# A change to a kernel

A Trainium2 kernel in Tile for eight cores. Each change is traced through the code before it is run; then its result is given, and at the end why.

## The inputs

From the reference program:

~~~python
kernel_name = 'mk_sandwich_d1_jaxref_r8_e17496'
~~~

The reference program's inputs, by name, type and shape, before any split over the cores:

~~~text
L0_attn_x: bfloat16 [8, 256, 128]
L0_attn_w_in: bfloat16 [384, 128]
L0_attn_b_in: bfloat16 [384]
L0_attn_w_out: bfloat16 [128, 128]
L0_attn_b_out: bfloat16 [128]
L0_ffn_centroid: bfloat16 [8, 128]
L0_ffn_Wg: bfloat16 [8, 128, 342]
L0_ffn_bg: bfloat16 [8, 342]
L0_ffn_W1: bfloat16 [8, 128, 342]
L0_ffn_b1: bfloat16 [8, 342]
L0_ffn_W2: bfloat16 [8, 342, 128]
L0_ffn_b2: bfloat16 [8, 128]
~~~

## The kernel

This version passes the check below.

~~~python
import concourse.bass as bass
from concourse import mybir
from concourse.masks import make_identity
F32 = mybir.dt.float32
BF16 = mybir.dt.bfloat16
ALU = mybir.AluOpType
ACT = mybir.ActivationFunctionType
B, L, D = 8, 256, 128
NE, H = 8, 342
NC3, HC = 3, 114
EPS = 1e-5
FILL_A, FILL_B = 12, 2
def input_shard_spec():
    return {"L0_attn_x": (("core_a", "core_b", "hbm"), None, None)}
def kernel(tc, ins, outs):
    nc = tc.nc
    out = outs[0]
    with (
        tc.sbuf_pool(name="const", bufs=1) as cp,
        tc.sbuf_pool(name="work", bufs=2) as wp,
        tc.psum_pool(name="pgu", bufs=5) as pgu,
        tc.psum_pool(name="py", bufs=1) as py,
    ):
        mine = cp.tile([128, 2, D], BF16, name="mine")
        every = cp.tile([128, B, 2 * D], BF16, name="every")
        with tc.manual_schedule():
            compute(tc, ins, cp, wp, pgu, py, mine)
        with tc.collective(replica_groups=[list(range(8))], shared_outs=[every[:]], sems=1) as coll:
            (recv,) = coll.sems
            coll.remote_dma_broadcast_einops(every[:], mine[:].rearrange("p j d -> p (j d)"), remote_sem=recv, repeat="R p f -> S p R f")
            coll.wait_inc(recv, 16, acquire=[every[:]])
        nc.sync.dma_start(out=out[:, :, :].rearrange("b (p j) d -> p b (j d)", j=2), in_=every[:])
def compute(tc, ins, cp, wp, pgu, py, mine):
    nc = tc.nc
    x_d = ins["L0_attn_x"]
    w_in, b_in = ins["L0_attn_w_in"], ins["L0_attn_b_in"]
    w_out, b_out = ins["L0_attn_w_out"], ins["L0_attn_b_out"]
    cen_d = ins["L0_ffn_centroid"]
    wg_d, bg_d = ins["L0_ffn_Wg"], ins["L0_ffn_bg"]
    w1_d, b1_d = ins["L0_ffn_W1"], ins["L0_ffn_b1"]
    w2_d, b2_d = ins["L0_ffn_W2"], ins["L0_ffn_b2"]
    V, S, P, G = nc.vector, nc.scalar, nc.tensor, nc.gpsimd
    RNG = range(2)
    def const(shape, dt, name):
        return cp.tile(shape, dt, name=name)
    x = const([128, 2, D], BF16, "x")
    wo = const([128, D], BF16, "wo")
    wv = const([128, D], BF16, "wv")
    bv = const([128, 1], BF16, "bv")
    bo = const([128, 1], BF16, "bo")
    wv_src = w_in[:, :].rearrange("(h s) i -> h s i", s=24)
    nc.sync.dma_start(out=wo[:], in_=w_out[:, :])
    nc.sync.dma_start(out=wv[:], in_=wv_src[:, 16:24, :])
    nc.sync.dma_start(out=x[:], in_=x_d[0].rearrange("(p j) d -> p j d", j=2))
    nc.sync.dma_start(out=bv[:], in_=b_in[:].rearrange("(h s) -> h s", s=24)[:, 16:24])
    nc.sync.dma_start(out=bo[:], in_=b_out[:].rearrange("(p o) -> p o", o=1))
    wg = const([128, NE, H], BF16, "wg")
    w1 = const([128, NE, H], BF16, "w1")
    w2 = const([HC + 1, NE, NC3, D], BF16, "w2")
    for e in range(0, NE, 2):
        nc.sync.dma_start(out=wg[:, e:e + 2, :], in_=wg_d[e:e + 2].rearrange("e d h -> d e h"))
        nc.sync.dma_start(out=w1[:, e:e + 2, :], in_=w1_d[e:e + 2].rearrange("e d h -> d e h"))
        nc.sync.dma_start(out=w2[:HC, e:e + 2], in_=w2_d[e:e + 2].rearrange("e (p c) d -> p e c d", c=NC3))
    idf = const([128, 128], F32, "idf")
    make_identity(nc, idf[:])
    cen = const([NE, D], BF16, "cen")
    bgn = const([NE, H], BF16, "bgn")
    b1n = const([NE, H], BF16, "b1n")
    G.dma_start(out=bgn[:], in_=bg_d[:, :])
    G.dma_start(out=b1n[:], in_=b1_d[:, :])
    G.dma_start(out=cen[:], in_=cen_d[:, :])
    G.dma_start(out=w2[HC:HC + 1, :, 0, :], in_=b2_d[:, :].rearrange("(o e) d -> o e d", o=1))
    iota_i = const([128, NE], mybir.dt.int32, "iota_i")
    G.iota(iota_i[:], [[1, NE]], base=0, channel_multiplier=0)
    half = const([128, 4], F32, "half")
    G.memset(half[:], 0.5)
    quart = const([128, 128], F32, "quart")
    G.memset(quart[:], 0.25)
    iota_f = const([128, NE], F32, "iota_f")
    G.tensor_copy(iota_f[:], iota_i[:])
    junk = const([128, 512], BF16, "junk")
    V.memset(junk[:], 0.0)
    eps = const([128, 1], F32, "eps")
    V.memset(eps[:], EPS)
    warm = const([128, 1], F32, "warm")
    S.activation(warm[:], eps[:], ACT.Sqrt)
    hb = [[const([HC + (c == 0), 2, D], BF16, f"hb{i}{c}") for c in range(NC3)] for i in RNG]
    for i in RNG:
        V.memset(hb[i][0][96:HC + 1], 1.0)
    cb = const([128, 128], BF16, "cb")
    V.tensor_scalar(cb[:], idf[:], 1.0 / D, None, ALU.subtract)
    idb = const([128, 128], BF16, "idb")
    V.tensor_copy(idb[:], idf[:])
    def bank():
        return pgu.tile([128, 512], F32, name="gu")
    def ybank(name):
        return py.tile([128, 512], F32, name=name)
    pb, wps, pq, p1w, pz0, pz1 = [bank() for _ in range(5)] + [ybank("ya")]
    pw = p1w[:, :256].bitcast(BF16)
    prt = pz1[:, 256:272]
    p1, pq, pb, pz0, pz1 = [t[:, :D] for t in (p1w, pq, pb, pz0, pz1)]
    pz = [pz0, pz1]
    def fill(n, cols):
        for _ in range(n):
            P.matmul(wps[:, :cols], junk[:, :128], junk[:, :cols], start=True, stop=True)
    fill(4, 512)
    P.matmul(p1, wo[:], cb[:], start=True, stop=True)
    p1h = const([128, D], BF16, "p1h")
    p1l = const([128, D], BF16, "p1l")
    S.copy(p1h[:], p1)
    wsum = const([128, 1], F32, "wsum")
    wjunk = const([128, D], F32, "wjunk")
    S.activation(wjunk[:], wv[:], ACT.Copy, accum_out=wsum[:])
    V.tensor_tensor(p1l[:], p1, p1h[:], ALU.subtract)
    pxt = ybank("yx")[:, :192].bitcast(BF16).rearrange("p (a d) -> p a d", d=D)
    xt = const([128, 2, D], BF16, "xt")
    xst = const([128, 2, 6], F32, "xst")
    mv1 = const([128, 2, 2], F32, "mv1")
    sd1 = const([128, 2], F32, "sd1")
    r1 = const([128, 2], F32, "r1")
    xc = const([128, 2, D], F32, "xc")
    mh = const([128, 1], BF16, "mh")
    ml = const([128, 1], BF16, "ml")
    V.tensor_scalar(mh[:], wsum[:], -1.0 / D, None, ALU.mult)
    V.bn_stats(xst[:, 0, :], x[:, 0, :])
    V.scalar_tensor_tensor(ml[:], wsum[:], -1.0 / D, mh[:], ALU.mult, ALU.subtract)
    V.bn_stats(xst[:, 1, :], x[:, 1, :])
    for j in RNG:
        V.bn_aggr(mv1[:, j, :], xst[:, j, :])
    def bcast(col):
        return col[:, 0:1].to_broadcast([128, 128])
    P.matmul(pq, wv[:], p1h[:], start=True, stop=False)
    for j in RNG:
        P.transpose(pxt[:, j, :], x[:, j, :], idb[:])
    S.copy(xt[:], pxt[:, 0:2, :])
    P.matmul(pq, wv[:], p1l[:], start=False, stop=False)
    P.matmul(pq, bcast(mh), p1h[:], start=False, stop=False)
    P.matmul(pq, bcast(mh), p1l[:], start=False, stop=False)
    P.matmul(pq, bcast(ml), p1h[:], start=False, stop=True)
    qh = const([128, D], BF16, "qh")
    ql = const([128, D], BF16, "ql")
    S.copy(qh[:], pq)
    S.activation(sd1[:], mv1[:, :, 1], ACT.Sqrt, bias=eps[:, 0:1])
    V.tensor_tensor(ql[:], pq, qh[:], ALU.subtract)
    V.reciprocal(r1[:], sd1[:])
    V.tensor_scalar(xc[:, 0, :], x[:, 0, :], mv1[:, 0, 0:1], None, ALU.subtract)
    P.matmul(pb, bcast(bv), p1h[:], start=True, stop=False)
    P.matmul(pb, bcast(bv), p1l[:], start=False, stop=False)
    P.matmul(pb, bcast(bo), cb[:], start=False, stop=True)
    bc = const([128, D], F32, "bc")
    S.copy(bc[:], pb)
    for j in RNG:
        P.matmul(pz[j], xt[:, j, :], qh[:], start=True, stop=False)
    for j in RNG:
        P.matmul(pz[j], xt[:, j, :], ql[:], start=False, stop=True)
    V.tensor_scalar(xc[:, 1, :], x[:, 1, :], mv1[:, 1, 0:1], None, ALU.subtract)
    y = const([128, 2, D], F32, "y")
    sq = const([128, 2, D], F32, "sq")
    v2 = const([128, 2], F32, "v2")
    e3 = const([128, 2], F32, "e3")
    sd2 = const([128, 2], F32, "sd2")
    r2 = const([128, 2], F32, "r2")
    x1 = const([128, 2, D], F32, "x1")
    w = const([128, 2, D], F32, "w")
    v3 = const([128, 2], F32, "v3")
    sd3 = const([128, 2], F32, "sd3")
    r3 = const([128, 2], F32, "r3")
    st = const([128, 2, 6], F32, "st")
    mv = const([128, 2, 2], F32, "mv")
    xs = const([128, 2, D], BF16, "xs")
    wh = const([128, 2, D], BF16, "wh")
    wl = const([128, 2, D], BF16, "wl")
    xsT = const([128, 2, D], BF16, "xsT")
    wT = const([128, 4, D], BF16, "wT")
    ct = const([128, NE], BF16, "ct")
    csq = const([128, NE], F32, "csq")
    bp = const([HC, 2, NC3, NE], F32, "bp")
    rr = const([128, 2], F32, "rr")
    s2 = const([128, 2], F32, "s2")
    pc2 = pq[:, :NE]
    cs = const([128, 2, NE], F32, "cs")
    fill(FILL_A - 6, 256)
    P.transpose(pxt[:, 2, :NE], cen[:], idb[:NE, :NE])
    for k, bn in enumerate((bgn, b1n)):
        for c in range(NC3):
            o = NE * (1 + k * NC3 + c)
            P.transpose(pxt[:HC, 2, o:o + NE], bn[:, c::NC3], idb[:NE, :NE])
    fill(5, 256)
    for j in RNG:
        V.scalar_tensor_tensor(y[:, j, :], pz[j], r1[:, j:j + 1], bc[:], ALU.mult, ALU.add)
    S.activation(sq[:, 0, :], y[:, 0, :], ACT.Square, scale=D ** -0.5, accum_out=v2[:, 0:1])
    S.activation(sd2[:, 0:1], v2[:, 0:1], ACT.Sqrt, bias=eps[:, 0:1])
    V.bn_stats(st[:, 0, :], y[:, 1, :])
    V.bn_aggr(mv[:, 0, :], st[:, 0, :])
    S.activation(sd2[:, 1:2], mv[:, 0, 1:2], ACT.Sqrt, bias=eps[:, 0:1])
    V.scalar_tensor_tensor(w[:, 0, :], xc[:, 0, :], sd2[:, 0:1], y[:, 0, :], ALU.mult, ALU.add)
    V.tensor_scalar(e3[:, 0:1], v2[:, 0:1], EPS, EPS, ALU.add, ALU.mult)
    V.tensor_scalar(e3[:, 1:2], mv[:, 0, 1:2], EPS, EPS, ALU.add, ALU.mult)
    V.scalar_tensor_tensor(w[:, 1, :], xc[:, 1, :], sd2[:, 1:2], y[:, 1, :], ALU.mult, ALU.add)
    S.activation(sq[:, 0, :], w[:, 0, :], ACT.Square, scale=D ** -0.5, accum_out=v3[:, 0:1])
    S.activation(sd3[:, 0:1], v3[:, 0:1], ACT.Sqrt, bias=e3[:, 0:1])
    for j in RNG:
        G.tensor_copy(wh[:, j, :], w[:, j, :])
        G.tensor_tensor(wl[:, j, :], w[:, j, :], wh[:, j, :], ALU.subtract)
    V.bn_stats(st[:, 1, :], w[:, 1, :])
    V.reciprocal(r3[:, 0:1], sd3[:, 0:1])
    V.bn_aggr(mv[:, 1, :], st[:, 1, :])
    V.tensor_scalar(xs[:, 0, :], w[:, 0, :], r3[:, 0:1], None, ALU.mult)
    S.activation(sd3[:, 1:2], mv[:, 1, 1:2], ACT.Sqrt, bias=e3[:, 1:2])
    tl = const([128, 1], F32, "tl")
    S.activation(tl[:], sd3[:, 1:2], ACT.Silu)
    V.tensor_scalar(ct[:], pxt[:, 2, :NE], -2.0, None, ALU.mult)
    V.tensor_tensor(csq[:], ct[:], ct[:], ALU.mult)
    V.reciprocal(r3[:, 1:2], sd3[:, 1:2])
    V.tensor_scalar(xs[:, 1, :], w[:, 1, :], r3[:, 1:2], None, ALU.mult)
    V.tensor_copy(bp[:].rearrange("p k c e -> p (k c e)"), pxt[:HC, 2, NE:7 * NE])
    pxs = ybank("yb")[:, :128].bitcast(BF16).rearrange("p (a d) -> p a d", d=D)
    for j in RNG:
        P.transpose(pxs[:, j, :], xs[:, j, :], idb[:])
        P.transpose(pw[:, 2 * j * D:(2 * j + 1) * D], wh[:, j, :], idb[:])
        fill(FILL_B, 128)
    for j in RNG:
        P.transpose(pw[:, (2 * j + 1) * D:(2 * j + 2) * D], wl[:, j, :], idb[:])
    P.matmul(pc2, quart[:], csq[:], start=True, stop=True)
    V.tensor_copy(xsT[:], pxs)
    V.tensor_copy(wT[:].rearrange("p a b -> p (a b)"), pw)
    V.reciprocal(r2[:], sd2[:])
    G.tensor_copy(v3[:, 1:2], mv[:, 1, 1:2])
    G.tensor_tensor(rr[:], r3[:], r3[:], ALU.mult)
    G.tensor_tensor(s2[:], v3[:], rr[:], ALU.mult)
    G.tensor_scalar(s2[:], s2[:], float(D), None, ALU.mult)
    for j in RNG:
        S.activation(cs[:, j, :], pc2, ACT.Identity, bias=s2[:, j:j + 1])
    xsTf = xsT[:].rearrange("p a b -> p (a b)")
    def gate_up(e, between=None):
        banks = [bank()[:HC] for _ in range(NC3)]
        for c in range(NC3):
            P.matmul(banks[c][:, :256], wg[:, e, c::NC3], xsTf, start=True, stop=True)
            P.matmul(banks[c][:, 256:], w1[:, e, c::NC3], xsTf, start=True, stop=True)
            if between:
                between(c)
        return banks
    def glu(e, banks, between=None):
        hs = []
        for c in range(NC3):
            s = wp.tile([HC, 256], BF16, name=f"s{c}")
            S.activation(s[:], banks[c][:, :256], ACT.Silu, bias=bp[:, 0, c, e:e + 1])
            h = hb[e % 2][c]
            V.scalar_tensor_tensor(h[:HC].rearrange("p a b -> p (a b)"), banks[c][:, 256:], bp[:, 1, c, e:e + 1], s[:],
                                   ALU.add, ALU.mult)
            hs.append(h)
            if between:
                between(c)
        return hs
    def down(e, hs):
        ye = [ybank("yx")] * 2 if e == 0 else [ybank("ya"), ybank("yb")]
        ye = [ye[j][:, j * D:(j + 1) * D] for j in RNG]
        for j in RNG:
            for c in range(NC3):
                P.matmul(ye[j], hs[c][:, j, :], w2[:HC + (c == 0), e, c, :], start=(c == 0), stop=(c == NC3 - 1))
        return ye
    we = const([128, 2, NE], F32, "we")
    acc = [const([128, D], F32, f"acc{j}") for j in RNG]
    def gather(e, ye, eng):
        for j in RNG:
            on_dve = e == NE - 1 or (e > 0 and j == 1)
            if on_dve != (eng is V):
                continue
            if on_dve:
                V.scalar_tensor_tensor(acc[j][:], ye[j], we[:, j, e:e + 1], acc[j][:], ALU.mult, ALU.add)
            elif e == 0:
                S.activation(acc[j][:], ye[j], ACT.Copy, scale=we[:, j, e:e + 1])
            else:
                t = wp.tile([128, D], F32, name=f"t{j}")
                S.activation(t[:], ye[j], ACT.Copy, scale=we[:, j, e:e + 1])
                G.tensor_tensor(acc[j][:], acc[j][:], t[:], ALU.add)
    def logits(c):
        if c == 1:
            for j in RNG:
                P.matmul(prt[:, 8 * j:8 * j + 8], wT[:, 2 * j, :], ct[:], start=True, stop=False)
                P.matmul(prt[:, 8 * j:8 * j + 8], wT[:, 2 * j + 1, :], ct[:], start=False, stop=True)
    g0 = gate_up(0, logits)
    g1 = gate_up(1)
    S16 = [128, 2, NE]
    d2 = const(S16, F32, "d2")
    top = const([128, 2, 8], F32, "top")
    idx = const([128, 2, 8], mybir.dt.uint32, "idx")
    idxf = const([128, 2, 2], F32, "idxf")
    dist = const([128, 2, 2], F32, "dist")
    df = const([128, 2], F32, "df")
    th = const([128, 2], F32, "th")
    w0 = const([128, 2], F32, "w0")
    msk = const([128, 2, 2, NE], F32, "msk")
    for j in RNG:
        V.scalar_tensor_tensor(d2[:, j, :], prt[:, 8 * j:8 * j + 8], r3[:, j:j + 1], cs[:, j, :], ALU.mult, ALU.add)
    def route_a(c):
        if c == 0:
            V.tensor_scalar(d2[:], d2[:], 1e-12, None, ALU.max)
            for j in RNG:
                V.max(top[:, j, :], d2[:, j, :])
            G.tensor_tensor(dist[:], top[:, :, 0:2], half[:].rearrange("p (a b) -> p a b", a=2), ALU.pow)
            G.tensor_tensor(df[:], dist[:, :, 0], dist[:, :, 1], ALU.subtract)
            for j in RNG:
                G.tensor_scalar(x1[:, j, :], w[:, j, :], r2[:, j:j + 1], mv1[:, j, 0:1], ALU.mult, ALU.add)
        elif c == 1:
            for j in RNG:
                V.max_index(idx[:, j, :], top[:, j, :], d2[:, j, :])
            V.tensor_copy(idxf[:], idx[:, :, 0:2])
        else:
            for k in RNG:
                V.tensor_tensor(msk[:, k], iota_f[:].unsqueeze(1).to_broadcast(S16), idxf[:, :, k:k + 1].to_broadcast(S16), ALU.is_equal)
    def route_b(c):
        if c == 0:
            V.tensor_tensor(msk[:, 0], msk[:, 0], msk[:, 1], ALU.subtract)
        elif c == 1:
            S.activation(th[:], df[:], ACT.Tanh, scale=0.5)
        else:
            V.tensor_scalar(w0[:], th[:], 0.5, 0.5, ALU.mult, ALU.add)
    hs = glu(0, g0, route_a)
    for e in range(NE):
        ye = down(e, hs)
        if e == 0:
            ye_first = ye
        if e + 2 < NE:
            g2 = gate_up(e + 2)
        def mid(c, e=e, ye=ye):
            if e == 0:
                route_b(c)
            elif e == 1 and c == 0:
                V.tensor_tensor(we[:], we[:], msk[:, 1], ALU.add)
                gather(0, ye_first, S)
            elif e > 0 and c == 1:
                gather(e, ye, V)
        if e + 1 < NE:
            if e == 1:
                V.tensor_tensor(we[:], msk[:, 0], w0[:].unsqueeze(2).to_broadcast(S16), ALU.mult)
            hs = glu(e + 1, g1, mid)
            if e > 0:
                gather(e, ye, S)
        g1 = g2
    ye_prev = ye
    tl2 = const([128, 1], F32, "tl2")
    S.activation(tl2[:], eps[:], ACT.Sqrt)
    gather(NE - 1, ye_prev, V)
    fst = const([128, 2, 6], F32, "fst")
    mv4 = const([128, 2, 2], F32, "mv4")
    sd4 = const([128, 2], F32, "sd4")
    r4 = const([128, 2], F32, "r4")
    ac = const([128, 2, D], F32, "ac")
    for j in RNG:
        V.bn_stats(fst[:, j, :], acc[j][:])
    for j in RNG:
        V.bn_aggr(mv4[:, j, :], fst[:, j, :])
        S.activation(sd4[:, j:j + 1], mv4[:, j, 1:2], ACT.Sqrt, bias=eps[:, 0:1])
    for j in RNG:
        V.tensor_scalar(ac[:, j, :], acc[j][:], mv4[:, j, 0:1], None, ALU.subtract)
    for j in RNG:
        V.reciprocal(r4[:, j:j + 1], sd4[:, j:j + 1])
    for j in RNG:
        V.scalar_tensor_tensor(mine[:, j, :], ac[:, j, :], r4[:, j:j + 1], x1[:, j, :], ALU.mult, ALU.add)
~~~

## The check

Each version is built for the chip and then run in the instruction-level simulator with its race detector on. The run must end, and the outputs must be finite and agree with the reference within bounds. A version can fail by a data race, a semaphore race, a deadlock, NaN or inf, wrong values, a read of memory that it has not written, or a refusal by the build. The simulator fills memory that was never written with NaN and refuses most reads of bytes that still belong to an earlier tile. Tile gives a tile its slot at its first write; tiles of one tag take their slots in the order in which the code first writes them, while other ready work may be reordered; a deadlock over slots is found when the kernel is built.

## Change 1, to the kernel above

~~~diff
--- before.py
+++ after.py
@@ -68,6 +68,8 @@
     b1n = const([NE, H], BF16, "b1n")
     G.dma_start(out=bgn[:], in_=bg_d[:, :])
     G.dma_start(out=b1n[:], in_=b1_d[:, :])
+    brow = const([1, NE * H], BF16, "brow")
+    G.dma_start(out=brow[:], in_=bg_d[:, :].rearrange("e h -> (e h)").rearrange("(o n) -> o n", o=1))
     G.dma_start(out=cen[:], in_=cen_d[:, :])
     G.dma_start(out=w2[HC:HC + 1, :, 0, :], in_=b2_d[:, :].rearrange("(o e) d -> o e d", o=1))
     iota_i = const([128, NE], mybir.dt.int32, "iota_i")
@@ -80,6 +82,8 @@
     G.tensor_copy(iota_f[:], iota_i[:])
     junk = const([128, 512], BF16, "junk")
     V.memset(junk[:], 0.0)
+    ones = const([1, 256], BF16, "ones")
+    V.memset(ones[:], 1.0)
     eps = const([128, 1], F32, "eps")
     V.memset(eps[:], EPS)
     warm = const([128, 1], F32, "warm")
@@ -218,10 +222,11 @@
     for j in RNG:
         P.transpose(pxs[:, j, :], xs[:, j, :], idb[:])
         P.transpose(pw[:, 2 * j * D:(2 * j + 1) * D], wh[:, j, :], idb[:])
+        if j == 0:
+            P.matmul(pc2, quart[:], csq[:], start=True, stop=True)
         fill(FILL_B, 128)
     for j in RNG:
         P.transpose(pw[:, (2 * j + 1) * D:(2 * j + 2) * D], wl[:, j, :], idb[:])
-    P.matmul(pc2, quart[:], csq[:], start=True, stop=True)
     V.tensor_copy(xsT[:], pxs)
     V.tensor_copy(wT[:].rearrange("p a b -> p (a b)"), pw)
     V.reciprocal(r2[:], sd2[:])
@@ -235,7 +240,9 @@
     def gate_up(e, between=None):
         banks = [bank()[:HC] for _ in range(NC3)]
         for c in range(NC3):
-            P.matmul(banks[c][:, :256], wg[:, e, c::NC3], xsTf, start=True, stop=True)
+            if c == 0:
+                P.matmul(banks[c][:, :256], brow[:, e * H:(e + 1) * H:NC3], ones[:], start=True, stop=False)
+            P.matmul(banks[c][:, :256], wg[:, e, c::NC3], xsTf, start=(c > 0), stop=True)
             P.matmul(banks[c][:, 256:], w1[:, e, c::NC3], xsTf, start=True, stop=True)
             if between:
                 between(c)
@@ -244,7 +251,10 @@
         hs = []
         for c in range(NC3):
             s = wp.tile([HC, 256], BF16, name=f"s{c}")
-            S.activation(s[:], banks[c][:, :256], ACT.Silu, bias=bp[:, 0, c, e:e + 1])
+            if c == 0:
+                S.activation(s[:], banks[c][:, :256], ACT.Silu)
+            else:
+                S.activation(s[:], banks[c][:, :256], ACT.Silu, bias=bp[:, 0, c, e:e + 1])
             h = hb[e % 2][c]
             V.scalar_tensor_tensor(h[:HC].rearrange("p a b -> p (a b)"), banks[c][:, 256:], bp[:, 1, c, e:e + 1], s[:],
                                    ALU.add, ALU.mult)
@@ -263,7 +273,7 @@
     acc = [const([128, D], F32, f"acc{j}") for j in RNG]
     def gather(e, ye, eng):
         for j in RNG:
-            on_dve = e == NE - 1 or (e > 0 and j == 1)
+            on_dve = e == NE - 1 or (e % 2 == 1 and j == 1)
             if on_dve != (eng is V):
                 continue
             if on_dve:
@@ -293,30 +303,20 @@
     msk = const([128, 2, 2, NE], F32, "msk")
     for j in RNG:
         V.scalar_tensor_tensor(d2[:, j, :], prt[:, 8 * j:8 * j + 8], r3[:, j:j + 1], cs[:, j, :], ALU.mult, ALU.add)
-    def route_a(c):
+    def route(c):
         if c == 0:
-            V.tensor_scalar(d2[:], d2[:], 1e-12, None, ALU.max)
             for j in RNG:
                 V.max(top[:, j, :], d2[:, j, :])
-            G.tensor_tensor(dist[:], top[:, :, 0:2], half[:].rearrange("p (a b) -> p a b", a=2), ALU.pow)
-            G.tensor_tensor(df[:], dist[:, :, 0], dist[:, :, 1], ALU.subtract)
-            for j in RNG:
-                G.tensor_scalar(x1[:, j, :], w[:, j, :], r2[:, j:j + 1], mv1[:, j, 0:1], ALU.mult, ALU.add)
-        elif c == 1:
             for j in RNG:
                 V.max_index(idx[:, j, :], top[:, j, :], d2[:, j, :])
-            V.tensor_copy(idxf[:], idx[:, :, 0:2])
-        else:
+            G.tensor_scalar(dist[:], top[:, :, 0:2], 1e-12, None, ALU.max)
+            G.tensor_tensor(dist[:], dist[:], half[:].rearrange("p (a b) -> p a b", a=2), ALU.pow)
+            G.tensor_tensor(df[:], dist[:, :, 0], dist[:, :, 1], ALU.subtract)
+            G.tensor_copy(idxf[:], idx[:, :, 0:2])
             for k in RNG:
-                V.tensor_tensor(msk[:, k], iota_f[:].unsqueeze(1).to_broadcast(S16), idxf[:, :, k:k + 1].to_broadcast(S16), ALU.is_equal)
-    def route_b(c):
-        if c == 0:
-            V.tensor_tensor(msk[:, 0], msk[:, 0], msk[:, 1], ALU.subtract)
-        elif c == 1:
-            S.activation(th[:], df[:], ACT.Tanh, scale=0.5)
-        else:
-            V.tensor_scalar(w0[:], th[:], 0.5, 0.5, ALU.mult, ALU.add)
-    hs = glu(0, g0, route_a)
+                G.tensor_tensor(msk[:, k], iota_f[:].unsqueeze(1).to_broadcast(S16), idxf[:, :, k:k + 1].to_broadcast(S16), ALU.is_equal)
+            G.tensor_tensor(msk[:, 0], msk[:, 0], msk[:, 1], ALU.subtract)
+    hs = glu(0, g0, route)
     for e in range(NE):
         ye = down(e, hs)
         if e == 0:
@@ -324,17 +324,20 @@
         if e + 2 < NE:
             g2 = gate_up(e + 2)
         def mid(c, e=e, ye=ye):
-            if e == 0:
-                route_b(c)
-            elif e == 1 and c == 0:
-                V.tensor_tensor(we[:], we[:], msk[:, 1], ALU.add)
-                gather(0, ye_first, S)
-            elif e > 0 and c == 1:
+            if e > 1 and c == 1:
                 gather(e, ye, V)
         if e + 1 < NE:
             if e == 1:
-                V.tensor_tensor(we[:], msk[:, 0], w0[:].unsqueeze(2).to_broadcast(S16), ALU.mult)
+                S.activation(th[:], df[:], ACT.Tanh, scale=0.5)
+                G.tensor_scalar(w0[:], th[:], 0.5, 0.5, ALU.mult, ALU.add)
+                G.tensor_tensor(we[:], msk[:, 0], w0[:].unsqueeze(2).to_broadcast(S16), ALU.mult)
+                G.tensor_tensor(we[:], we[:], msk[:, 1], ALU.add)
+                for j in RNG:
+                    G.tensor_scalar(x1[:, j, :], w[:, j, :], r2[:, j:j + 1], mv1[:, j, 0:1], ALU.mult, ALU.add)
             hs = glu(e + 1, g1, mid)
+            if e == 1:
+                gather(0, ye_first, S)
+                gather(1, ye, V)
             if e > 0:
                 gather(e, ye, S)
         g1 = g2
~~~

### Trace

1. Hunks in diff order.
 - `brow` [1, 2736] BF16 is added, filled by a GpSimd DMA from `bg_d`.
 - `ones` [1, 256] BF16 is added, filled by a VectorE memset.
 - The `pc2` matmul (columns 0-7 of `pq`'s bank) moves ahead of the first `fill(FILL_B, 128)`.
 - `gate_up` gains a K=1 matmul for c == 0, and the `wg` matmul of c == 0 loses its start flag.
 - `glu` drops the bias at c == 0.
 - `gather` changes its split: DVE keeps j == 1 only for odd e, and both j at e == 7. Tag `t1` comes into use.
 - `route_a` and `route_b` merge into `route`, with the clamp, index copy and masks on GpSimd.
 - The rest (`th`, `w0`, `we`, `x1`) moves to e == 1, and `gather(0)` and `gather(1, V)` move after `glu(2)`.

2. `brow` and `ones`: who writes them, and are they legal? `brow` is written whole by `G.dma_start(out=brow[:], ...)`, 8 × 342 = 2736 elements, the count of `bg_d`. The two rearranges merge two adjacent dims and add a size-1 dim. Should the source dtype differ from BF16, the queue is GpSimd, where the Trainium skill on DMA allows a cast. `V.memset(ones[:], 1.0)` covers all 256 columns. Both live in `cp` with one slot each. The growth is about 6 KB per partition, and the weights take about 17 KB, so space is no issue.

3. The moved `pc2` matmul: is `csq` ready, and is the bank free? `csq` is written by `V.tensor_tensor(csq[:], ct[:], ct[:], ALU.mult)`, which stands above in the code. `ct` comes from `pxt[:, 2, :NE]`, transposed much earlier. No input of `csq` depends on `pxs` or `pw`, so PE waiting there closes no cycle. `pq`'s last earlier readers, `S.copy(qh[:], pq)` and the `ql` subtract, stand long before. The neighbours on PE write `pxs` (tag yb), `pw` (in `p1w`) and `wps`, all other banks, so `start=True` clears nobody's bits. The reader `cs` remains below, and `pq`'s slot cannot be released before it.

4. Bias matmul, shapes and index. At e = 0 the slice is `0:342:3`, 114 entries. At e = 3 it is `1026:1368:3`, and at e = 7 it is `2394:2736:3`, ending inside 2736. Entry p is bg[e, 3p]. The weight slice `wg[:, e, 0::3]` gives column p = hidden unit 3p, and the old bias for c == 0 was `bn[:, 0::3]`, the same units. lhsT [1, 114] with rhs [1, 256] gives [114, 256], matching `banks[0][:, :256]`. Both operands start at partition 0 and are BF16.

5. Accumulation bits in that bank. Order: `brow` with start=True, stop=False; `wg` with start=False, stop=True; then `w1` into columns 256-511 with start=True. The first clears the bank's bits in the four quadrants touched and sets columns 0-255. The second finds those bits set and adds. The third clears the bits, not the data, and nothing adds to columns 0-255 later, so the sum survives. For c = 1 and 2, `start=(c > 0)` is True and there is no bias matmul. No other group opens in that bank between: `between(c)` writes `prt` in tag ya and runs after the `w1` matmul.

6. Could K=1 followed by K=128 be two row tiles racing in one bank? The Trainium skill on PSUM reports collisions for writes from different row tiles of one tiling mode. Here the K=1 operand starts at row 0, and the K=128 matmul covers all rows including that strip, so they are not disjoint row tiles. The TensorE page states that matmuls start and complete in program order. That settles it for these two; for a K=1 instruction beside a full one, no collision is reported.

7. `glu`: at c == 0 the Silu reads the sum with the bias already in it; at c = 1 and 2 the `bp` bias stays. `bp[:, 1, 0, e]` is still used for the up path and still written. `bp[:, 0, 0, :]` merely goes unread.

8. `route` after c == 0 of `glu(0)`. `V.max` now reads unclamped `d2`, whose two halves are written just before by `scalar_tensor_tensor`. The clamp is applied to the two chosen values: `G.tensor_scalar(dist[:], top[:, :, 0:2], 1e-12, None, ALU.max)`. Max is monotone, so clamping after selection gives the same values, and only values below 1e-12 could change a choice. `pow` then sees a positive base, so no NaN arises. `max_index` searches the same unclamped `d2` that `top` came from, so every value is found.

9. GpSimd legality in `route`. `top`, `idx`, `msk`, `iota_f` and `half` are all SBUF tiles, so no PSUM operand reaches GpSimd. `idx` is uint32 copied to F32, values 0 to 7, exact. `is_equal` on GpSimd with broadcast sources is new in the printed code; the Trainium skill does not say which ALU operations that engine refuses. This stays a residual build risk. Dependencies among these instructions, and `V` to `G`, are tracked tile by tile. All are elementwise in partition, so each Q7 core reads what it wrote itself.

10. e == 1 block. `df` is written in `route` under `glu(0)`, before `th`. `w0`, `we` and `we + msk[:, 1]` follow on GpSimd in order. `msk[:, 0]` already has `msk[:, 1]` subtracted, so `we` = w0·(m0 − m1) + m1, as before. `x1` needs `w`, `r2` and `mv1`, all ready, and is read only at the end. First reader of `we` is `gather(0, ye_first, S)` after `glu(2)`.

11. `gather` by trips.
 - e = 0: both j take the `elif e == 0` arm on S and initialise `acc`.
 - e = 1: `gather(1, ye, V)` adds j = 1, then `gather(1, ye, S)` does j = 0 through `t0`.
 - e = 2: `mid` calls V at c == 1, which skips both j; S does both, through `t0` and `t1`, with GpSimd adds.
 - e = 3: V takes j = 1 in `mid`, S takes j = 0.
 - e = 6: S does both. e = 7: V does both.
 Each expert is added once per j, and `acc` is initialised before any add. `mid` at e = 1 does nothing since it needs `e > 1`, so there is no duplicate.

12. Slots of ya, yb, yx. `ye_first` holds yx, and no yx tile follows, so reading it after `down(1)` is safe. `down(2)` first writes ya and yb after both gathers of expert 1 stand in the code. For e = 2 the ya and yb readers come before `down(3)`. No read meets a replaced tile.

13. Slots of gu and a possible cycle. Each `gate_up(e + 2)` has six banks demanded from five, so its third bank waits for c == 0 of `glu(e + 1)`. At e = 1 that Silu stands behind `th` on S. `th` needs `df`, which needs `top`, which needs `prt` and `cs`, none from `gate_up(3)`. V's share of `glu(2)` no longer stands behind `we`. On PE, `down(1)` needs `hs` of `glu(1)` and the freed ya and yb, whose readers (`d2`, `xsT`) are earlier. At the start, `gate_up(1)`'s third bank waits on `glu(0)` c == 0, behind V's `d2`, whose `prt` is written inside `gate_up(0)`. No loop closes.

14. Weighing. No certain fault was met. The riskiest new access is the K=1 bias sum in the gate bank, closed by `start=(c > 0)` together with the finished group before `w1`'s start. What remains is a build refusal of a GpSimd operation. The forecast is that the version passes.

Verdict before the run: it passes the check (chance of passing: 84 in 100).

### Result

The version was refused by the build.

~~~text
AssertionError: tensor_tensor on nc.gpsimd: is_equal with in0 dt.float32, in1 dt.float32 and out dt.float32 has no Pool-engine datapath: with a floating-point out the Pool engine runs only pow, or add, subtract and mult on floating-point inputs (neuron-cc: NCC_IBIR766 "the Pool engine only supports pow/add/subtract/mult for float TensorTensor", or NCC_IXCG966 / NCC_IXCG083 when in0 is a 32- or 64-bit integer); use nc.vector.tensor_tensor
~~~

## Trying a fix

Step 9 of the trace left `is_equal` on GpSimd as a residual build risk, and the message confirms it: `iota_f`, `idxf` and `msk` are all F32, and a float `tensor_tensor` there runs only pow, add, subtract and mult. The compare belongs on `nc.vector`; the other printed GpSimd `tensor_tensor` calls use allowed operations.

~~~diff
--- before.py
+++ after.py
@@ -315,5 +315,5 @@
             G.tensor_copy(idxf[:], idx[:, :, 0:2])
             for k in RNG:
-                G.tensor_tensor(msk[:, k], iota_f[:].unsqueeze(1).to_broadcast(S16), idxf[:, :, k:k + 1].to_broadcast(S16), ALU.is_equal)
+                V.tensor_tensor(msk[:, k], iota_f[:].unsqueeze(1).to_broadcast(S16), idxf[:, :, k:k + 1].to_broadcast(S16), ALU.is_equal)
             G.tensor_tensor(msk[:, 0], msk[:, 0], msk[:, 1], ALU.subtract)
     hs = glu(0, g0, route)
~~~

The patched line is the compare of the passing kernel, on the same engine with the same operands. VectorE now waits there for the GpSimd copy into `idxf`, which needs only `idx` and the short GpSimd work before it, so no cycle over slots arises. The clamp's `tensor_scalar` with max was already accepted before the refused call. A fault hidden so far could lie in the K=1 bias matmul or the later GpSimd arithmetic; neither looks likely. Chance of passing: 86 in 100.

The patched version passed the check.

The run confirms that `is_equal` was the only operation for which the build refused the version. With it back on VectorE the version passes in the simulator, though it was not run on a chip. The patch cures the fault for the check. It gives up part of the move of the masks to GpSimd: VectorE runs both compares again and waits for the GpSimd copy into `idxf`. The mask subtraction stays on GpSimd.

## Why change 1 failed

The rule comes from the message: with a floating-point output, a `tensor_tensor` on the Pool engine runs only `pow`, or add, subtract and mult on floating-point inputs. Before the change the same comparison was issued as `V.tensor_tensor(msk[:, k], ...)`, and that engine choice kept it within the rule. The clamp with `ALU.max` is a `tensor_scalar`, which this rule does not cover, and the build accepted it.

On a chip. The build refuses this version, so no program exists and nothing reaches a chip.

The trace in hindsight. Step 9 reached the exact line and left it open: "This stays a residual build risk." Step 14 then called the K=1 bias sum the riskiest new access while naming a build refusal as what remained, and the verdict gave 84. An unresolved legality question about an operation moved to another engine deserved first place. The patched version keeps the K=1 bias sum and passes.

The printed code offered a pointer: the passing kernel's GpSimd `tensor_tensor` calls use only `subtract`, `mult`, `add` and `pow`, while its one `is_equal` line sits on `V`. That pattern alone is not proof; the rule itself comes from the message.

One smaller slip. Step 1 lists `we` among the values that move to e == 1, but the passing kernel already computed `we` there, on `V`; the change moves those two instructions to `G`.

To carry over. When a change moves a `tensor_tensor` from VectorE to GpSimd, check its ALU operation with the output dtype: by this message, a floating-point output on that engine allows only `pow`, or add, subtract and mult on floating-point inputs, so a comparison such as `is_equal` is refused.
